# A change to a kernel

A Trainium2 kernel in raw Bass. Each change is traced through the code before it is run; then its result is given, and at the end why.

## The inputs

The reference program's inputs, by name, type and shape:

~~~text
x: float32 [12500, 128]
src: int32 [412500]
dst: int32 [412500]
edge_attr_50: float32 [412500, 50]
edge_weight: float32 [412500]
L0_gnn_W1: float32 [128, 128]
L0_gnn_b1: float32 [128]
L0_gnn_W2: float32 [128, 128]
L0_gnn_b2: float32 [128]
L1_gnn_lin1_w: float32 [128, 128]
L1_gnn_nn_w1: float32 [128, 50]
L1_gnn_nn_b1: float32 [128]
L1_gnn_nn_w2: float32 [128, 128]
L1_gnn_nn_b2: float32 [128]
L1_gnn_lin2_w: float32 [128, 128]
L1_gnn_lin2_b: float32 [128]
~~~

## The kernel

This version passes the check below. Parts that the changes do not touch are left out, as marked.

~~~python
from contextlib import ExitStack
import concourse.bass as bass
from concourse import mybir
D = 128
P = 128
N = 12500
E = 412500
GAUSS = 50
UNIT = 512
G = UNIT // P
UNITS = -(-N // UNIT)
NPAD = UNITS * UNIT
SUB = 8
HALF = SUB // 2
HE = HALF * P
TE = SUB * P
T = -(-E // TE)
EPAD = T * TE
NGRP = -(-T // P)
WIN = 42
KEEP = 3 * WIN
MAXJOBS = T * (-(-N // WIN))
LN_EPS = 1e-5
CREDIT = 4
# ... lines 25 to 30 left out
PARTS = 4
PT = -(-T // PARTS)
PART_COLS = PT * SUB
TURN = 3
SLOTS = TURN * PT
PART_ROWS = SLOTS * BLOCK
TABLES = 2
# ... lines 38 to 44 stand in the diff
PAIRS = NB + SUB
PLAN_STEPS = 9
assert SUMMING % 2 == 0 and TABLE_TILES % 2 == 0
assert PT * TE // BLOCK + NB < SLOTS and NB < PT
def edge_network_kernel(nc, x_rows, x_cols, src_cols, dst_cols, w_cols, dst_rows,
                        attr_cols, W1, b1, W2, b2, lin1T, nn1T, nn2T, nnb2, lin2T, lin2b, out):
    f32, i32, i16, bf16 = mybir.dt.float32, mybir.dt.int32, mybir.dt.int16, mybir.dt.bfloat16
# ... lines 52 to 54 left out
    ds = bass.ds
    ctx = ExitStack()
    with ctx:
        def sb(name, shape, dt):
            return ctx.enter_context(nc.sbuf_tensor(name, shape, dt))
        def sem(name):
            return ctx.enter_context(nc.semaphore(name))
# ... lines 62 to 73 stand in the diff
        meta = sb("meta", [P, T * SUB, 2], f32)
        base = sb("base", [P, T + 1], i32)
        basef = sb("basef", [P, T], f32)
        nwin = sb("nwin", [P, T + 1], i32)
        ident = sb("ident", [P, P], f32)
        lower = sb("lower", [P, P], bf16)
        ones16 = sb("ones16", [P, P], bf16)
# ... lines 81 to 89 left out
        pidx = sb("pidx", [P, 1], f32)
        spare_rows = sb("spare_rows", [P, SUB], f32)
        half_pi = sb("half_pi", [P, 1], f32)
        eps = sb("eps", [P, 1], f32)
        ones3 = sb("ones3", [P, P], bf16)
        bias3 = {n: sb(f"bias3_{n}", [P, HE], bf16) for n in ("b2", "nnb2", "lin2b")}
        zero = sb("zero", [P, 4 * RW], f32)
        zero16 = sb("zero16", [P, P], bf16)
        ends = sb("ends", [P, PARTS * PT], i32)
        tail = sb("tail", [P, 1], i32)
        slot_node = sb("slot_node", [P, PARTS * SLOTS + TURN], i32)
        slot_row = sb("slot_row", [P, PARTS * SLOTS + TURN], i32)
        w_sb = {n: sb(f"w_{n}", [P, D], f32) for n in ("W1", "W2", "lin1T", "nn2T", "lin2T")}
        nn1 = sb("nn1", [P, D], f32)
        b1c = sb("b1c", [P, 1], f32)
        bank = [ctx.enter_context(nc.psum_tensor(f"bank{i}", [P, 512], f32)) for i in range(8)]
        aggT = sb("aggT", [D, NPAD + P], f32)
        x_loaded = sem("x_loaded")
        gathered = [sem(f"gathered{s}") for s in range(SUB)]
        landed = [[sem(f"landed{k}_{h}") for h in range(2)] for k in range(2)]
        with ExitStack() as c0:
# ... lines 111 to 122 left out
            src_cols_in, dst_cols_in, w_in = sem("src_cols_in"), sem("dst_cols_in"), sem("w_in")
# ... lines 124 to 127 left out
            s_dv, parted, bucketed, turns_done, env_steps = (
                sem(n) for n in ("window_steps", "src_parted", "bucketed", "turns_done", "envelope_steps"))
            g = [min(P, T - P * i) for i in range(NGRP)]
            COLS = T * SUB
            bucket_i = aggT[:, 0:COLS].bitcast(i32)
            place_i = aggT[:, COLS:2 * COLS].bitcast(i32)
# ... lines 134 to 136 left out
            with nc.Block() as block:
                @block.sync
                def _(sp):
                    for i in range(NGRP):
                        sp.dma_start(rows_i[0:g[i], i, :], dst_rows[P * i:P * i + g[i], :]).then_inc(dst_in[i], 16)
                    sp.dma_start(wgt[:, :], w_cols).then_inc(w_in, 16)
# ... lines 143 to 146 left out
                    sp.dma_start(base[:, 0:T], base_d[0:T, :].rearrange("t o -> o t").broadcast_to([P, T])).then_inc(s_tab, 16)
                    sp.dma_start(nwin[:, 0:T], nwin_d[0:T, :].rearrange("t o -> o t").broadcast_to([P, T])).then_inc(s_tab, 16)
                    for i in range(NGRP):
                        sp.wait_ge(dst_half, i + 1)
                        sp.dma_start(dst16[P * i:P * i + g[i], :], rows_h[0:g[i], i, :]).then_inc(s_st, 16)
                    sp.wait_ge(s_st, 16 * NGRP)
# ... lines 153 to 159 stand in the diff
                    act.dma_start(nn1[0:GAUSS + 1, :], nn1T).then_inc(nn1_in, 16)
                    act.dma_start(dst_i, dst_cols).then_inc(dst_cols_in, 16)
                    for i in range(NGRP):
                        act.wait_ge(dst_in[i], 16)
                        nc.scalar.activation(rows_h[0:g[i], i, :], rows_i[0:g[i], i, :], ACT.Copy).then_inc(dst_half, 1)
                    act.wait_ge(dst_cols_in, 16)
                    nc.scalar.activation(dstf[:, :], dst_i, ACT.Copy)
                    act.wait_ge(parted, 1)
                    nc.scalar.activation(bucket16[:, :], bucket_i, ACT.Copy).then_inc(bucketed, 1)
                    act.wait_ge(parted, 2)
# ... lines 170 to 179 left out
                def _(pool):
# ... lines 181 to 222 left out
                    for i, n in enumerate(("b2", "nnb2", "lin2b")):
                        for k in range(3):
                            pool.dma_start(bias3[n][k:k + 1, :], bpart[0:1, k, i, :, :].rearrange("o a d -> o (a d)")).then_inc(s_b3, 16)
                    pool.wait_ge(s_b3, 16 * 9)
                    for s in range(SUB):
                        pool.wait_ge(gathered[s], 16)
                @block.vector
                def _(dve):
# ... lines 231 to 236 stand in the diff
                    hi, mid, lo = (bpart[0:1, k, :, 0, :] for k in range(3))
                    dve.tensor_copy(hi, brow[:, :, :]).then_inc(s_split, 1)
# ... lines 239 to 245 left out
                    dve.tensor_copy(bpart[:, :, :, 1:4, :].rearrange("o k i a d -> o (k i) a d"),
                                    bpart[:, :, :, 0:1, :].rearrange("o k i a d -> o (k i) a d")
                                    .broadcast_to([1, 9, 3, D])).then_inc(s_split, 1)
# ... lines 249 to 255 left out
                    dve.tensor_scalar(span_f[:, :], most[:, :], (WIN - 1) / 2, 1.0 / WIN, ALU.subtract, ALU.mult).then_inc(s_dv, 1)
                    dve.wait_ge(s_dv, 2 * NGRP + 2)
                    dve.tensor_single_scalar(span_f[:, :], span_f[:, :], MAGIC, ALU.add).then_inc(s_dv, 1)
# ... lines 259 to 266 stand in the diff
                    dve.tensor_scalar(turned, turned, MAGIC, -2 * CUTOFF, ALU.subtract, ALU.mult).then_inc(turns_done, 1)
                    dve.wait_ge(turns_done, 2)
                    dve.tensor_tensor(turned, wgt[:, :], turned, ALU.add).then_inc(turns_done, 1)
                    dve.wait_ge(s_pool, 18)
                    for k in range(3):
                        dve.tensor_scalar(past[:, k:k + 1], pidx[:, :], float(WIN * (k + 1)), -float(WIN) if k < 2 else -float(2 * NPAD),
                                          ALU.is_ge, ALU.mult).then_inc(past_set, 1)
                    for k in range(3):
                        dve.wait_ge(past_set, 3 + k)
                        dve.tensor_tensor(pidx[:, :], pidx[:, :], past[:, k:k + 1], ALU.add).then_inc(past_set, 1)
# ... lines 277 to 282 left out
        with ExitStack() as c1:
            def sb1(name, shape, dt):
                return c1.enter_context(nc.sbuf_tensor(name, shape, dt))
            with ExitStack() as c2:
                def sb2(name, shape, dt):
                    return c2.enter_context(nc.sbuf_tensor(name, shape, dt))
                gidx = [sb2(f"gidx{h}", [P, HALF], i32) for h in range(2)]
# ... lines 290 to 296 left out
                attr = sb2("attr", [P, 2, HE], f32)
                soft1 = [sb2(f"soft1_{h}", [P, HE], f32) for h in range(2)]
                hid = sb2("hid", [P, 2, HE], f32)
                cnt_i, blocks_i = sb2("bucket_rows_i", [P, 1], i32), sb2("bucket_blocks_i", [P, 1], i32)
                blocks, next_row = sb2("bucket_blocks", [P, P], f32), sb2("next_row", [P, 1], f32)
                at_or_past, used = sb2("at_or_past", [P, SLOTS], bf16), sb2("used_rows", [P, SLOTS], f32)
                turns_f = sb2("turns_f", [P, 2], f32)
                weights_in = sem("weights_in")
                gidx_ready = [sem(f"gidx_ready{h}") for h in range(2)]
                summed, onehot_ready, fixed_set = sem("summed"), sem("onehot_ready"), sem("fixed_set")
                flushed, rel_set, passed, passed_sp = sem("flushed"), sem("rel_set"), sem("passed_pool"), sem("passed_sp")
# ... lines 308 to 314 left out
                attr_padded, attr_in = sem("attr_padded"), sem("attr_in")
                z1_set, abs1, exp1, ln1, hid_set = (sem(n) for n in ("z1_set", "abs1", "exp1", "ln1", "hid_set"))
                hid_st = sem("hid_stored")
                blocks_cleared = sem("blocks_cleared")
                parts = [(q, q * PT, min((q + 1) * PT, T)) for q in range(PARTS)]
                def made(k, h):
                    return 2 * k + h + 1
                def taken_up(k, h):
                    return 2 * k + h + 3
                with nc.Block() as block:
                    @block.sync
                    def _(sp):
                        sp.dma_start(aggT[:, 0:NPAD], x_cols).then_inc(x_loaded, 16)
                        for n, v in (("W1", W1), ("W2", W2), ("lin1T", lin1T), ("nn2T", nn2T), ("lin2T", lin2T)):
                            sp.dma_start(w_sb[n][:, :], v).then_inc(weights_in, 16)
                        sp.dma_start(b1c[:, :], b1).then_inc(weights_in, 16)
                        def store_hidden(t):
# ... lines 332 to 360 stand in the diff
                            nc.scalar.activation(soft1[h][:, :], bank[2 + h][:, :], ACT.Abs).then_inc(abs1, 1)
                            act.wait_ge(abs1, made(t, h))
                            nc.scalar.activation(soft1[h][:, :], soft1[h][:, :], ACT.Exp, scale=-1.0).then_inc(exp1, 1)
                            act.wait_ge(exp1, made(t, h))
# ... lines 365 to 383 stand in the diff
                    def _(pool):
                        jobs = TileTable(pool, "pool0", nwin)
                        with pool.Fori(0, T) as t:
                            windows = jobs.windows()
                            with pool.Fori(0, windows):
                                j = jobs.number()
                                for s in range(SUB):
# ... lines 391 to 397 stand in the diff
                                        bass.IndirectOffsetOnAxis(ap=gidx[s // HALF][:, s % HALF:s % HALF + 1], axis=0),
                                    ).then_inc(gathered[s], 16)
                                jobs.step()
                    @block.tensor
                    def _(pe):
# ... lines 403 to 411 left out
                        nc.tensor.matmul(bank[0][:, 0:WIN], lower[:, :], zero16[:, 0:WIN], start=True, stop=True).then_inc(summed, SUB)
                        for h in range(2):
                            nc.tensor.matmul(bank[2 + h][:, :], ident[:, :], zero[:, 0:HE], start=True, stop=True).then_inc(z1_set, 1)
                        pe.sem_inc(counted, 1)
                        jobs = TileTable(pe, "pe0", nwin)
                        for q, first, past_last in parts:
                            plan_part(q)
                            with pe.Fori(first, past_last) as t:
                                windows = jobs.windows()
# ... lines 421 to 424 left out
                                for s in range(SUB):
                                    ins = nc.tensor.matmul(in_tile, ones16[:, :], oha[:, s, :], start=(s == 0), stop=(s == SUB - 1))
# ... lines 427 to 444 left out
                    def _(dve):
# ... lines 446 to 458 left out
                        def hidden(t, h):
# ... lines 460 to 462 left out
                        def plan_part(q):
# ... lines 464 to 483 left out
                            at = slice(q * SLOTS, (q + 1) * SLOTS)
# ... lines 485 to 496 left out
                        for q, first, past_last in parts:
                            plan_part(q)
                            with dve.Fori(first, past_last) as t:
# ... lines 500 to 505 left out
                                windows = jobs.windows()
                                with dve.Fori(0, windows):
                                    j = jobs.number()
                                    node = jobs.first_node()
# ... lines 510 to 512 left out
                                    for s in range(SUB):
                                        ins = dve.tensor_scalar(onehot[:, s, :], cols[:, 0:WIN], rel[:, s:s + 1], wgt[:, ds(here + s, 1)],
# ... lines 515 to 538 left out
                                if q + 1 < PARTS:
                                    dve.wait_ge(bucket_counts, NB + t)
                                    count_bucket(dve, counts, bucket16, cols, hits, q + 1, t - first).then_inc(bucket_counts, 1)
# ... lines 542 to 553 left out
                        dve.tensor_single_scalar(tail[:, :], turns_f[:, 1:2], MAGIC, ALU.subtract)
            layer0_nodes(nc, sem, sb1, aggT, x_rows, x1_d, h1_parts, w_sb, b1c, bias3, ones3, ident, eps, zero, spare, bank, landed)
# ... lines 556 to 562 stand in the diff
def done(c, h):
# ... lines 564 to 569 stand in the diff
class TileTable:
    def __init__(self, engine, name, nwin, base=None):
        self.engine, self.nwin, self.base = engine, nwin, base
        self.job, self.count, self.next_count, self.node, self.next_node = (
            engine.alloc_register(f"{name}_{r}") for r in ("job", "count", "next_count", "node", "next_node"))
        engine.reg_mov(self.job, 0)
# ... lines 576 to 578 left out
    def windows(self):
        self.engine.reg_mov(self.count, self.next_count)
        if self.base is not None:
            self.engine.reg_mov(self.node, self.next_node)
        return self.engine.snap(self.count, min_val=1, max_val=-(-N // WIN))
    def number(self):
        return self.engine.snap(self.job, min_val=0, max_val=MAXJOBS)
    def first_node(self):
        return self.engine.snap(self.node, min_val=0, max_val=NPAD - WIN)
    def read_ahead(self, t):
        self.engine.reg_load(self.next_count, self.nwin[0:1, bass.ds(t + 1, 1)])
        if self.base is not None:
            self.engine.reg_load(self.next_node, self.base[0:1, bass.ds(t + 1, 1)])
    def step(self):
        self.engine.reg_add(self.job, self.job, 1)
        if self.base is not None:
            self.engine.reg_add(self.node, self.node, WIN)
class RowTable:
    def __init__(self, engine, name):
        self.engine = engine
        self.sent = [engine.alloc_register(f"{name}_sent{b}") for b in range(2)]
        for b in range(2):
            engine.reg_mov(self.sent[b], 0)
    def number(self, b):
        return self.engine.snap(self.sent[b], min_val=0, max_val=MAXJOBS)
    def step(self, b):
        self.engine.reg_add(self.sent[b], self.sent[b], 1)
# ... lines 606 to 619 stand in the diff
                             mybir.AluOpType.is_equal, mybir.AluOpType.add, accum_out=counts[:, bass.ds(b, 1)])
def prime(engine, spare, semaphore, zero):
    engine.dma_start(spare, zero[0:1, 0:16]).then_inc(semaphore, 16)
def wait_apart(engine, semaphore, value, passed):
    engine.wait_ge(semaphore, value)
    engine.sem_inc(passed, 1)
# ... lines 626 to 674 left out
def layer0_nodes(nc, sem, sbuf, aggT, x_rows, x1_d, h1_parts, w_sb, b1c, bias3, ones3, ident, eps, zero, spare, bank, landed):
    f32, bf16, i32 = mybir.dt.float32, mybir.dt.bfloat16, mybir.dt.int32
# ... lines 677 to 684 left out
    hid, std_set, x1T_set, h1_set, high_set, mid_set = (sem(f"n_{n}") for n in ("hid", "std", "x1T", "h1", "high", "mid"))
# ... lines 686 to 690 left out
    with nc.Block() as block:
        @block.sync
        def _(sp):
# ... lines 694 to 713 left out
        def _(pe):
# ... lines 715 to 727 left out
            def turn(c, h):
# ... lines 729 to 731 left out
                for g in range(G):
                    ins = nc.tensor.transpose(bank[4 + k][:, g * P:g * P + P], x1[k][:, g, :], ident[:, :])
                ins.then_inc(turned, 1)
            def linear(c, h):
# ... lines 736 to 738 left out
                for g in range(G):
                    ins = nc.tensor.matmul(bank[6 + k][:, g * P:g * P + P], x1T[k][:, g * P:g * P + P], w_sb["lin1T"][:, :],
# ... lines 741 to 747 left out
        def _(act):
# ... lines 749 to 763 left out
            def take_h1(c, h):
                k = h % 2
                act.wait_ge(lin, done(c, h))
                act.wait_ge(rest_set, freed(c, h))
                nc.scalar.activation(h1[k][:, :, :], bank[6 + k][:, :].rearrange("p (g d) -> p g d", g=G),
                                     ACT.Copy).then_inc(h1_set, 1)
                act.wait_ge(parts_stored[k], 16 * (turns(c, h) + 1))
                act.wait_ge(h1_set, done(c, h))
                nc.scalar.activation(parts[k][:, :, 0, :], h1[k][:, :, :], ACT.Copy).then_inc(high_set, 1)
                act.wait_ge(rest_set, done(c, h))
                nc.scalar.activation(parts[k][:, :, 2, :], rest[k][:, :, :], ACT.Copy).then_inc(mid_set, 1)
# ... lines 775 to 783 left out
        def _(pool):
# ... lines 785 to 792 left out
        def _(dve):
# ... lines 794 to 800 left out
            def norm(c, h):
                k = h % 2
                dve.wait_ge(std_set, done(c, h))
                dve.wait_ge(x1_stored[k], 16 * (turns(c, h) + 1))
                wait_apart(dve, turned, freed(c, h), passed)
                layer_norm_rows(dve, steps, passed, c, h, y[k], mean_var[k], std[k], rstd[k], x1[k])
            def second_part(c, h):
                k = h % 2
                dve.wait_ge(high_set, done(c, h))
                dve.wait_ge(parts_set, freed(c, h))
                dve.tensor_tensor(rest[k][:, :, :], h1[k][:, :, :], parts[k][:, :, 0, :], ALU.subtract).then_inc(rest_set, 1)
            def third_part(c, h):
                k = h % 2
                dve.wait_ge(mid_set, done(c, h))
                dve.wait_ge(rest_set, done(c, h))
                dve.tensor_tensor(parts[k][:, :, 1, :], rest[k][:, :, :], parts[k][:, :, 2, :], ALU.subtract).then_inc(parts_set, 1)
            for s in (rest_set, parts_set):
                dve.sem_inc(s, CREDIT)
# ... lines 819 to 843 stand in the diff
    hot_set, summed1, added = (sem(n) for n in ("hot_set", "summed1", "added"))
    alone = PT + BEHIND
    most_pairs = (PARTS * PT - SUMMING) // 2
    pairs = SUMMING // 2
    def room(sent):
        return 16 * HALF * (sent + 1)
# ... lines 850 to 855 left out
    with nc.Block() as block:
        @block.sync
        def _(sp):
# ... lines 859 to 892 stand in the diff
                    wait_apart(sp, summed1, first_slot(c, k), passed_sp)
                sp.dma_start(block_rows[k][:, :, :, :].rearrange("p u g d -> p u (g d)"),
# ... lines 895 to 915 stand in the diff
                with sp.Fori(first, past_last) as c:
                    for k in range(2):
                        tile_beside_sums(c, k, sorted_d[tables[k]])
            for b in range(2):
                for h in range(2):
                    wait_apart(sp, landed[b][h], room(sent.number(b)), passed_sp)
            with sp.Fori(0, tail_pairs(sp)) as c:
                for k in range(2):
                    find_blocks(*following(c + pairs, k))
                    load_blocks(*following(c + pairs, k), sorted_d[TABLES - 1])
# ... lines 926 to 957 stand in the diff
                    pe.wait_ge(hot_set, first_slot(c, k) + u + 1)
                    for s in range(HALF):
# ... lines 960 to 974 stand in the diff
                for k in range(2):
                    sum_turn(c + pairs, k)
        @block.scalar
        def _(act):
            jobs = TileTable(act, "act1", nwin)
            sent = RowTable(act, "act1")
            def softplus_2(j, h):
                act.wait_ge(z2_set, done(j, h))
                act.wait_ge(filt_set, freed(j, h))
                nc.scalar.activation(soft2[h][:, :], bank[2 + h][:, :], ACT.Abs).then_inc(abs2, 1)
                act.wait_ge(abs2, done(j, h))
                nc.scalar.activation(soft2[h][:, :], soft2[h][:, :], ACT.Exp, scale=-1.0).then_inc(exp2, 1)
                act.wait_ge(exp2, done(j, h))
                nc.scalar.activation(soft2[h][:, :], soft2[h][:, :], ACT.Ln, bias=0.5, scale=0.5).then_inc(ln2, 1)
# ... lines 989 to 995 stand in the diff
                    j = jobs.number()
                    softplus_2(j, 0)
                    put_meta(b, 0, here)
                    jobs.read_ahead(t)
                    softplus_2(j, 1)
                    put_meta(b, 1, here)
                    jobs.step()
                    sent.step(b)
# ... lines 1004 to 1013 stand in the diff
            sent = RowTable(pool, "pool1")
            def scatter(j, b, h, table):
                pool.wait_ge(sidx_set, done(j, h))
                pool.wait_ge(meta_set, done(j, h))
                for s in range(HALF):
                    if s == 0:
                        wait_apart(pool, msg_set, done(j, h), passed)
                    else:
                        pool.sem_inc(passed, 1)
                    pool.indirect_dma_start(table, bass.IndirectOffsetOnAxis(ap=sidx[b][h][:, s:s + 1], axis=0),
                                            rows[b][h][:, s, :], None).then_inc(landed[b][h], 16)
            def windows_of(t, b, table):
                windows = jobs.windows()
                with pool.Fori(0, windows):
                    j = jobs.number()
                    scatter(j, b, 0, table)
                    jobs.read_ahead(t)
                    scatter(j, b, 1, table)
# ... lines 1032 to 1038 stand in the diff
        @block.vector
        def _(dve):
# ... lines 1041 to 1050 stand in the diff
                dve.wait_ge(off_set, 4 * j + 1)
                dve.tensor_tensor(off[:, :], off[:, :], off[:, :], ALU.mult).then_inc(off_set, 1)
                dve.wait_ge(off_set, 4 * j + 3)
                dve.scalar_tensor_tensor(aside[:, :], off[:, :], WIN * WIN / 4, away[:, :], ALU.is_gt, ALU.mult).then_inc(off_set, 1)
            def message(j, b, h, here):
                dve.wait_ge(ln2, done(j, h))
                dve.wait_ge(msg_set, freed(j, h))
                dve.scalar_tensor_tensor(filt[h][:, :], bank[2 + h][:, :], 0.0, soft2[h][:, :], ALU.max, ALU.add).then_inc(filt_set, 1)
                dve.wait_ge(off_set, 4 * j + 4)
# ... lines 1060 to 1073 stand in the diff
                dve.wait_ge(rel_set, t + j0 + 1)
                dve.tensor_single_scalar(lowest[:, :], basef[:, ds(t, 1)], (WIN - 1) / 2, ALU.add)
                dve.tensor_tensor(rel0[:, :], pidx[:, :], basef[:, ds(t, 1)], ALU.add).then_inc(rel_set, 1)
# ... lines 1077 to 1083 stand in the diff
                    message(j, b, 1, here)
                    dve.tensor_single_scalar(lowest[:, :], lowest[:, :], float(WIN), ALU.add)
                    dve.tensor_single_scalar(rel0[:, :], rel0[:, :], float(WIN), ALU.add).then_inc(rel_set, 1)
                    jobs.step()
                    sent.step(b)
            def hot_block(c, k, u):
# ... lines 1090 to 1092 left out
                dve.tensor_tensor(hot[u][:, :, :], cols[:, :].rearrange("p (o n) -> p o n", o=1).broadcast_to([P, HALF, P]),
                                  block_rows[k][:, u, :, D:D + 1].broadcast_to([P, HALF, P]), ALU.is_equal).then_inc(hot_set, 1)
            def add_turn(c, k):
                for u in range(TURN):
                    dve.reg_load(nodes[u], slot_node[0:1, ds(first_slot(c, k) + u, 1)])
                for u in range(TURN):
                    at = dve.snap(nodes[u], min_val=0, max_val=NPAD)
                    dve.wait_ge(summed1, first_slot(c, k) + u + 1 + TURN)
                    dve.wait_ge(added, first_slot(c, k) + u + TURN)
                    dve.tensor_tensor(aggT[:, ds(at, P)], aggT[:, ds(at, P)], sums[u][:, 0:P], ALU.add).then_inc(added, 1)
# ... lines 1103 to 1111 stand in the diff
                    dve.memset(rows[b][h][:, :, D + 1:RW], 0.0)
            in_pairs(dve, 0, alone, windows_of)
            for u in range(TURN):
# ... lines 1115 to 1121 stand in the diff
                    add_turn(c + pairs, k)
def layer1_nodes(nc, sem, sbuf, x1_d, aggT, lin2T, bias3, ones3, ident, eps, zero, spare, bank, out):
    f32 = mybir.dt.float32
    ALU, ACT = mybir.AluOpType, mybir.ActivationFunctionType
    two = lambda name, shape: [sbuf(f"f_{name}{k}", shape, f32) for k in range(2)]
    x1, y, o = (two(n, [P, G, D]) for n in ("x1", "y", "o"))
# ... lines 1128 to 1135 left out
    with nc.Block() as block:
        @block.sync
        def _(sp):
# ... lines 1139 to 1144 left out
        def _(pe):
            def linear(u):
# ... lines 1147 to 1149 left out
                for g in range(G):
                    at = u * UNIT + g * P
                    ins = nc.tensor.matmul(bank[2 + k][:, g * P:g * P + P], aggT[:, at:at + P], lin2T[:, :],
# ... lines 1153 to 1158 left out
        def _(act):
# ... lines 1160 to 1174 left out
        def _(pool):
# ... lines 1176 to 1185 left out
        def _(dve):
# ... lines 1187 to 1207 left out
    x, src, dst, attr, w = (np.asarray(a) for a in (x, src, dst, edge_attr_50, edge_weight))
# ... lines 1209 to 1214 left out
    at = np.zeros((1 + GAUSS, EPAD), attr.dtype)
    at[0] = 1
# ... lines 1217 to 1221 left out
    ins = {
        "x_rows": xp, "x_cols": tr(xp), "src_cols": cols(src), "dst_cols": cols(dst), "w_cols": cols(w),
        "dst_rows": dst.reshape(T, TE), "attr_cols": at,
        "W1": np.asarray(L0_gnn_W1), "b1": np.asarray(L0_gnn_b1).reshape(D, 1), "W2": np.asarray(L0_gnn_W2),
        "b2": row(L0_gnn_b2), "lin1T": tr(L1_gnn_lin1_w),
        "nn1T": np.concatenate([row(L1_gnn_nn_b1), tr(L1_gnn_nn_w1)]), "nn2T": tr(L1_gnn_nn_w2),
# ... lines 1228 to 1235 left out
~~~

## The check

Each version is built for the chip and then run in the instruction-level simulator with its race detector on. The run must end, and the outputs must be finite and agree with the reference within bounds. A version can fail by a data race, a semaphore race, a deadlock, NaN or inf, wrong values, a read of memory that it has not written, or a refusal by the build. The simulator fills memory that was never written with NaN and refuses most reads of bytes that still belong to an earlier tile.

## Change 1, to the kernel above

~~~diff
--- before.py
+++ after.py
@@ -38,7 +38,7 @@
 TABLE_PARTS = PARTS // TABLES
 TABLE_TILES = TABLE_PARTS * PT
 TABROWS = TABLE_PARTS * PART_ROWS
-BEHIND = 4
+BEHIND = 6
 SPIN = 6
 SPIN0 = 3
 SUMMING = T - PT - BEHIND
@@ -62,12 +62,12 @@
         dst16 = nc.dram_tensor("dst16", [T, TE], i16, kind="Internal").ap()
         base_d = nc.dram_tensor("base_d", [NGRP * P, 1], i32, kind="Internal").ap()
         nwin_d = nc.dram_tensor("nwin_d", [NGRP * P, 1], i32, kind="Internal").ap()
-        hid_d = nc.dram_tensor("hidden", [T + 1, 2, P, HE], f32, kind="Internal").ap()
+        hid_d = nc.dram_tensor("hidden", [T + 2, 2, P, HE], f32, kind="Internal").ap()
         x1_d = nc.dram_tensor("x1_d", [NPAD, D], f32, kind="Internal").ap()
         h1_parts = nc.dram_tensor("h1_parts", [NPAD, 3 * D], bf16, kind="Internal").ap()
         spare = nc.dram_tensor("spare", [32, 16], f32, kind="Internal").ap()
         sorted_d = [nc.dram_tensor(f"sorted_messages{k}", [TABROWS + TE, RW], f32, kind="Internal").ap() for k in range(TABLES)]
-        srci = sb("srci", [P, T * SUB], i32)
+        srci = sb("srci", [P, (T + 1) * SUB], i32)
         dstf = sb("dstf", [P, T * SUB], f32)
         wgt = sb("wgt", [P, T * SUB], f32)
         rank = sb("rank", [P, T * SUB], f32)
@@ -153,7 +153,7 @@
                     sp.wait_ge(s_tab, 32)
                 @block.scalar
                 def _(act):
-                    act.dma_start(srci[:, :], src_cols).then_inc(src_cols_in, 16)
+                    act.dma_start(srci[:, 0:COLS], src_cols).then_inc(src_cols_in, 16)
                     for i, v in enumerate((b2, nnb2, lin2b)):
                         act.dma_start(brow[0:1, i, :], v).then_inc(s_brow, 16)
                     act.wait_ge(padded, 5)
@@ -231,6 +231,7 @@
                     dve.memset(least[:, :], 0).then_inc(cleared, 1)
                     dve.memset(most[:, :], 0).then_inc(cleared, 1)
                     dve.memset(slot_node[:, PARTS * SLOTS:], NPAD)
+                    dve.memset(srci[:, T * SUB:], 0)
                     dve.memset(slot_row[:, PARTS * SLOTS:], 0)
                     dve.wait_ge(cleared, 2)
                     dve.wait_ge(s_brow, 48)
@@ -259,8 +260,8 @@
                     dve.wait_ge(s_dv, 2 * NGRP + 3)
                     dve.tensor_single_scalar(most[:, :], span_f[:, :], MAGIC - 1, ALU.subtract).then_inc(s_win, 1)
                     dve.wait_ge(src_cols_in, 16)
-                    dve.tensor_single_scalar(bucket_i, srci[:, :], 7, ALU.arith_shift_right).then_inc(parted, 1)
-                    dve.tensor_single_scalar(place_i, srci[:, :], P - 1, ALU.bitwise_and).then_inc(parted, 1)
+                    dve.tensor_single_scalar(bucket_i, srci[:, 0:COLS], 7, ALU.arith_shift_right).then_inc(parted, 1)
+                    dve.tensor_single_scalar(place_i, srci[:, 0:COLS], P - 1, ALU.bitwise_and).then_inc(parted, 1)
                     dve.wait_ge(w_in, 16)
                     dve.tensor_scalar(turned, wgt[:, :], 1.0 / (2 * CUTOFF), MAGIC, ALU.mult, ALU.add).then_inc(turns_done, 1)
                     dve.wait_ge(turns_done, 1)
@@ -332,29 +333,30 @@
                             wait_apart(sp, hid_set, taken_up(t, 1), passed_sp)
                             sp.dma_start(hid_d[ds(t, 1), :, :, :].rearrange("o h p e -> p (o h) e"), hid[:, :, :]).then_inc(hid_st, 16)
                         prime(sp, spare[16:17, :], hid_st, zero)
-                        sp.wait_ge(attr_padded, 1)
                         end = sp.alloc_register("sp0_end")
                         for k in range(TABLES):
                             with sp.Fori(k * TABLE_TILES, min((k + 1) * TABLE_TILES, T)) as t:
-                                wait_apart(sp, z1_set, made(t, 1), passed_sp)
-                                sp.dma_start(attr[0:GAUSS + 1, :, :].rearrange("a h e -> a (h e)"), attr_cols[:, ds(t * TE, TE)]).then_inc(attr_in, 16)
                                 store_hidden(t)
                                 wait_apart(sp, ends_ready, t + 1, passed_sp)
                                 sp.reg_load(end, ends[0:1, ds(t, 1)])
                                 row = sp.snap(end, min_val=0, max_val=TABROWS - BLOCK)
                                 sp.dma_start(sorted_d[k][ds(row, BLOCK), :].rearrange("(p g) d -> p (g d)", p=P), zero[:, :]).then_inc(blocks_cleared, 16)
                         store_hidden(T)
+                        sp.dma_start(hid_d[T + 1, :, :, :].rearrange("h p e -> p h e"), hid[:, :, :]).then_inc(hid_st, 16)
                         for q in range(PARTS):
                             sp.reg_load(end, ends[0:1, q * PT + NB:q * PT + NB + 1])
                             row = sp.snap(end, min_val=0, max_val=TABROWS - BLOCK)
                             sp.dma_start(sorted_d[q // TABLE_PARTS][ds(row, 2 * BLOCK), :].rearrange("(k p g) d -> p k (g d)", k=2, p=P),
                                          zero[:, :].rearrange("p (o e) -> p o e", o=1).broadcast_to([P, 2, 4 * RW])).then_inc(blocks_cleared, 16)
-                        sp.wait_ge(hid_st, 16 * (T + 2))
+                        sp.wait_ge(hid_st, 16 * (T + 3))
                         sp.wait_ge(blocks_cleared, 16 * (T + PARTS))
                         sp.wait_ge(weights_in, 16 * 6)
                         sp.wait_ge(x_loaded, 16)
                     @block.scalar
                     def _(act):
+                        def load_attributes(t):
+                            act.wait_ge(z1_set, made(t, 1))
+                            act.dma_start(attr[0:GAUSS + 1, :, :].rearrange("a h e -> a (h e)"), attr_cols[:, ds(t * TE, TE)]).then_inc(attr_in, 16)
                         def soft_1(t, h):
                             act.wait_ge(z1_set, made(t, h))
                             act.wait_ge(hid_set, made(t, h))
@@ -365,19 +367,22 @@
                             nc.scalar.activation(soft1[h][:, :], soft1[h][:, :], ACT.Ln, bias=0.5, scale=0.5).then_inc(ln1, 1)
                         nc.scalar.preload_act_table_set("natural_log_exp_and_others")
                         jobs = TileTable(act, "act0", nwin)
+                        def copy_indices(t, h):
+                            for s in range(HALF * h, HALF * h + HALF):
+                                act.wait_ge(gathered[s], 16 * (jobs.number() + 1))
+                            nc.scalar.activation(gidx[h][:, :], srci[:, ds(t * SUB + HALF * h, HALF)],
+                                                 ACT.Copy).then_inc(gidx_ready[h], 1)
+                        copy_indices(0, 0)
+                        act.wait_ge(attr_padded, 1)
                         with act.Fori(0, T) as t:
-                            windows = jobs.windows()
-                            with act.Fori(0, windows):
-                                j = jobs.number()
-                                jobs.read_ahead(t)
-                                for h in range(2):
-                                    for s in range(HALF * h, HALF * h + HALF):
-                                        act.wait_ge(gathered[s], 16 * (j + 1))
-                                    nc.scalar.activation(gidx[h][:, :], srci[:, ds(t * SUB + HALF * h, HALF)],
-                                                         ACT.Copy).then_inc(gidx_ready[h], 1)
+                            copy_indices(t, 1)
+                            with act.Fori(0, jobs.windows()):
                                 jobs.step()
-                            for h in range(2):
-                                soft_1(t, h)
+                            jobs.read_ahead(t)
+                            soft_1(t, 0)
+                            copy_indices(t + 1, 0)
+                            load_attributes(t)
+                            soft_1(t, 1)
                         for h in range(2):
                             soft_1(T, h)
                     @block.gpsimd
@@ -391,7 +396,7 @@
                                     if s == HALF + 1:
                                         jobs.read_ahead(t)
                                     if s % HALF == 0:
-                                        pool.wait_ge(gidx_ready[s // HALF], j + 1)
+                                        pool.wait_ge(gidx_ready[s // HALF], t + 1)
                                     wait_apart(pool, summed, SUB * j + s + 1, passed)
                                     pool.indirect_dma_start(
                                         xg[s][:, :], None, x_rows,
@@ -556,7 +561,7 @@
         with ExitStack() as c4:
             layer1_edges(nc, sem, lambda n, s, d: c4.enter_context(nc.sbuf_tensor(n, s, d)), dst16, hid_d,
                          h1_parts, sorted_d, dstf, rank, meta, cols, basef, base, nwin, pidx, spare_rows,
-                         ones3, landed, bias3, w_sb["nn2T"], bank, aggT, slot_node, slot_row, tail)
+                         ones3, landed, bias3, w_sb["nn2T"], wgt, bank, aggT, slot_node, slot_row, tail)
         with ExitStack() as c6:
             layer1_nodes(nc, sem, lambda n, s, d: c6.enter_context(nc.sbuf_tensor(n, s, d)), x1_d, aggT, w_sb["lin2T"],
                          bias3, ones3, ident, eps, zero, spare, bank, out)
@@ -564,6 +569,8 @@
     return 2 * c + h + CREDIT + 1
 def freed(c, h):
     return 2 * c + h + CREDIT - 1
+def freed_in_set(n, h):
+    return 2 * n + h + CREDIT - 1
 def spin(nc, unread, ones3, bias3, times):
     for _ in range(times):
         nc.tensor.matmul(unread[:, :], ones3[:, :], bias3["b2"][:, :], start=True, stop=True)
@@ -606,14 +613,14 @@
 def in_pairs(engine, first, past_last, tile):
     if first % 2:
         with engine.Fori(first, first + 1) as t:
-            tile(t, 1)
+            tile(t, 1, first // 2)
     even = first + first % 2
     with engine.Fori(0, (past_last - even) // 2) as c:
         for b in range(2):
-            tile(c * 2 + (even + b), b)
+            tile(c * 2 + (even + b), b, c + even // 2)
     if past_last % 2:
         with engine.Fori(past_last - 1, past_last) as t:
-            tile(t, 0)
+            tile(t, 0, past_last // 2)
 def count_bucket(dve, counts, bucket16, cols, hits, q, b):
     first, past_last = q * PART_COLS, min((q + 1) * PART_COLS, T * SUB)
     return dve.tensor_scalar(hits[:, 0:past_last - first], bucket16[:, first:past_last], cols[:, bass.ds(b, 1)], 0.0,
@@ -819,25 +826,25 @@
             dve.sem_inc(steps, 2 * LN_STEPS)
             in_turn(dve, (2, residual), (0, third_part), (2, norm), (1, second_part))
 def layer1_edges(nc, sem, sbuf, dst16, hid_d, h1_parts, sorted_d, dstf, rank, meta, cols, basef, base, nwin,
-                 pidx, spare_rows, ones3, landed, bias3, nn2T, bank, aggT, slot_node, slot_row, tail):
+                 pidx, spare_rows, ones3, landed, bias3, nn2T, wgt, bank, aggT, slot_node, slot_row, tail):
     f32, i32, i16, bf16 = mybir.dt.float32, mybir.dt.int32, mybir.dt.int16, mybir.dt.bfloat16
     ALU, ACT, ds = mybir.AluOpType, mybir.ActivationFunctionType, bass.ds
-    hid = sbuf("e_hid", [P, 2, HE], f32)
+    hid = [wgt[:, TE * b:TE * b + TE].rearrange("p (h e) -> p h e", h=2) for b in range(2)]
     soft2 = [sbuf(f"soft2_{h}", [P, HE], f32) for h in range(2)]
     filt = [sbuf(f"filt{h}", [P, HE], f32) for h in range(2)]
     rows = [[sbuf(f"rows{b}_{h}", [P, HALF, RW], f32) for h in range(2)] for b in range(2)]
     sidx = [[sbuf(f"sidx{b}_{h}", [P, HALF], i32) for h in range(2)] for b in range(2)]
-    dstb, ohT = sbuf("dstb", [P, TE], i16), sbuf("ohT", [P, TE], bf16)
-    h1w = sbuf("h1w", [P, D], bf16)
+    dstb, ohT = ([sbuf(f"{n}{b}", [P, TE], dt) for b in range(2)] for n, dt in (("dstb", i16), ("ohT", bf16)))
+    h1w = [sbuf(f"h1w{b}", [P, D], bf16) for b in range(2)]
     rel0, lowest = sbuf("rel0", [P, 1], f32), sbuf("lowest", [P, 1], f32)
     off, away, aside = (sbuf(n, [P, SUB], f32) for n in ("off", "away", "aside"))
     block_rows = [sbuf(f"block_rows{k}", [P, TURN, HALF, RW], f32) for k in range(2)]
     hot = [sbuf(f"hot{u}", [P, HALF, P], f32) for u in range(TURN)]
     sums = [bank[0], bank[1], bank[6]]
-    hid_in = sem("hid_in")
-    dstb_in, h1w_in = sem("dstb_in"), sem("h1w_in")
-    z2_set, taken, abs2, exp2, ln2 = (sem(n) for n in ("z2_set", "taken_set", "abs2", "exp2", "ln2"))
-    oh_set, filt_set, msg_set, meta_set, sidx_set = (sem(n) for n in ("oh_set", "filt_set", "msg_set", "meta_set", "sidx_set"))
+    hid_in, dstb_in, h1w_in, oh_set, taken = ([sem(f"{n}{b}") for b in range(2)]
+                                              for n in ("hid_in", "dstb_in", "h1w_in", "oh_set", "taken_set"))
+    z2_set, abs2, exp2, ln2 = (sem(n) for n in ("z2_set", "abs2", "exp2", "ln2"))
+    filt_set, msg_set, meta_set, sidx_set = (sem(n) for n in ("filt_set", "msg_set", "meta_set", "sidx_set"))
     off_set, rel_set, zeros_set = sem("off_set"), sem("rel1_set"), sem("zeros_set")
     passed, passed_sp = sem("e_passed_pool"), sem("e_passed_sp")
     block_in = [sem(f"block_in{k}") for k in range(2)]
@@ -859,34 +866,20 @@
             jobs = TileTable(sp, "sp1", nwin, base)
             at = sp.alloc_register("sp1_turn_row")
             sent = RowTable(sp, "sp1")
-            begun = [[sp.alloc_register(f"sp1_begun{b}_{k}") for k in range(4)] for b in range(2)]
-            def load_hidden(t):
-                for b in range(2):
-                    sp.reg_mov(begun[b][3], begun[b][2])
-                    sp.reg_mov(begun[b][2], begun[b][1])
-                    sp.reg_mov(begun[b][1], begun[b][0])
-                    sp.reg_mov(begun[b][0], sent.sent[b])
-                j = jobs.number()
-                wait_apart(sp, z2_set, freed(j, 1), passed_sp)
-                sp.dma_start(hid[:, :, :], hid_d[ds(t + 1, 1), :, :, :].rearrange("o h p e -> p (o h) e")).then_inc(hid_in, 16)
             def load_windows(t, b):
                 windows = jobs.windows()
                 with sp.Fori(0, windows):
-                    j = jobs.number()
+                    n = sent.number(b)
                     node = jobs.first_node()
-                    wait_apart(sp, oh_set, j + 1, passed_sp)
-                    sp.dma_start(dstb[:, :], dst16[ds(t, 1), :].broadcast_to([P, TE])).then_inc(dstb_in, 16)
-                    wait_apart(sp, taken, freed(j, 1), passed_sp)
-                    sp.dma_start(h1w[0:KEEP, :], h1_parts[ds(node, WIN), :].rearrange("r (k d) -> k r d", k=3)).then_inc(h1w_in, 16)
+                    wait_apart(sp, oh_set[b], n + 1, passed_sp)
+                    sp.dma_start(dstb[b][:, :], dst16[ds(t, 1), :].broadcast_to([P, TE])).then_inc(dstb_in[b], 16)
+                    wait_apart(sp, taken[b], freed_in_set(n, 1), passed_sp)
+                    sp.dma_start(h1w[b][0:KEEP, :], h1_parts[ds(node, WIN), :].rearrange("r (k d) -> k r d", k=3)).then_inc(h1w_in[b], 16)
                     jobs.read_ahead(t)
                     jobs.step()
                     sent.step(b)
             def find_blocks(c, k):
                 sp.reg_load(at, slot_row[0:1, ds(first_slot(c, k), 1)])
-            def written():
-                for b in range(2):
-                    for h in range(2):
-                        wait_apart(sp, landed[b][h], room(sp.snap(begun[b][3], min_val=0, max_val=MAXJOBS)), passed_sp)
             def load_blocks(c, k, table, used=True):
                 row = sp.snap(at, min_val=0, max_val=TABROWS - TURN * BLOCK)
                 if used:
@@ -895,21 +888,14 @@
                              table[ds(row, TURN * BLOCK), :].rearrange("(u p g) d -> p u (g d)", u=TURN, p=P)).then_inc(block_in[k], 16)
             def tile_beside_sums(c, k, table):
                 t = c * 2 + (alone + k)
-                load_hidden(t)
                 load_windows(t, (alone + k) % 2)
                 find_blocks(*following(c, k))
-                written()
                 load_blocks(*following(c, k), table)
-            def tile_alone(t, b):
-                load_hidden(t)
+            def tile_alone(t, b, n):
                 load_windows(t, b)
-            for b in range(2):
-                for k in range(4):
-                    sp.reg_mov(begun[b][k], 0)
-            sp.wait_ge(zeros_set, 1)
+            sp.wait_ge(zeros_set, 2)
             in_pairs(sp, 0, alone, tile_alone)
             find_blocks(0, 0)
-            written()
             load_blocks(0, 0, sorted_d[0], used=False)
             change = TABLE_TILES // 2 - 1
             for first, past_last, tables in ((0, change, (0, 0)), (change, change + 1, (0, 1)), (change + 1, pairs, (1, 1))):
@@ -926,32 +912,37 @@
         @block.tensor
         def _(pe):
             jobs = TileTable(pe, "pe1", nwin)
-            def second_layer(t, j, h):
+            used = RowTable(pe, "pe1")
+            def second_layer(b, n, j, h):
                 pe.wait_ge(filt_set, freed(j, h))
                 nc.tensor.matmul(bank[2 + h][:, :], ones3[:, :], bias3["nnb2"][:, :], start=True, stop=False)
-                pe.wait_ge(hid_in, 16 * (t + 1))
+                pe.wait_ge(hid_in[b], 16 * (n + 1))
                 for s in range(HALF):
-                    ins = nc.tensor.matmul(bank[2 + h][:, s * P:s * P + P], hid[:, h, s * P:s * P + P], nn2T[:, :],
+                    ins = nc.tensor.matmul(bank[2 + h][:, s * P:s * P + P], hid[b][:, h, s * P:s * P + P], nn2T[:, :],
                                            start=False, stop=(s == HALF - 1))
                 ins.then_inc(z2_set, 1)
-            def take_h1(j, h):
-                pe.wait_ge(oh_set, j + 2)
-                pe.wait_ge(h1w_in, 16 * (j + 1))
+            def take_h1(b, j, h):
+                pe.wait_ge(oh_set[b], used.number(b) + 2)
+                pe.wait_ge(h1w_in[b], 16 * (used.number(b) + 1))
                 pe.wait_ge(msg_set, freed(j, h))
                 for s in range(HALF):
                     at = h * HE + s * P
-                    ins = nc.tensor.matmul(bank[4 + h][:, s * P:s * P + P], ohT[:, at:at + P], h1w[:, :], start=True, stop=True)
-                ins.then_inc(taken, 1)
-            def windows_of(t):
+                    ins = nc.tensor.matmul(bank[4 + h][:, s * P:s * P + P], ohT[b][:, at:at + P], h1w[b][:, :], start=True, stop=True)
+                ins.then_inc(taken[b], 1)
+            def windows_of(t, b, n):
                 windows = jobs.windows()
                 with pe.Fori(0, windows):
                     j = jobs.number()
-                    second_layer(t, j, 0)
-                    second_layer(t, j, 1)
+                    second_layer(b, n, j, 0)
+                    second_layer(b, n, j, 1)
                     jobs.read_ahead(t)
-                    take_h1(j, 0)
-                    take_h1(j, 1)
+                    take_h1(b, j, 0)
+                    take_h1(b, j, 1)
                     jobs.step()
+                    used.step(b)
+            def tile_alone(t, b, n):
+                windows_of(t, b, n)
+                spin(nc, bank[7], ones3, bias3, SPIN)
             def sum_turn(c, k):
                 for u in range(TURN):
                     pe.wait_ge(added, first_slot(c, k) + u + 1)
@@ -960,15 +951,13 @@
                         ins = nc.tensor.matmul(sums[u][:, 0:P], block_rows[k][:, u, s, 0:D], hot[u][:, s, :],
                                                start=(s == 0), stop=(s == HALF - 1))
                     ins.then_inc(summed1, 1)
-            for s in (z2_set, taken):
+            for s in (z2_set, *taken):
                 pe.sem_inc(s, CREDIT)
             pe.sem_inc(summed1, TURN)
-            with pe.Fori(0, alone) as t:
-                windows_of(t)
-                spin(nc, bank[7], ones3, bias3, SPIN)
+            in_pairs(pe, 0, alone, tile_alone)
             with pe.Fori(0, pairs) as c:
                 for k in range(2):
-                    windows_of(c * 2 + (alone + k))
+                    windows_of(c * 2 + (alone + k), (alone + k) % 2, c + (alone + k) // 2)
                     sum_turn(c, k)
                     spin(nc, bank[7], ones3, bias3, SPIN)
             with pe.Fori(0, tail_pairs(pe)) as c:
@@ -989,7 +978,10 @@
             def put_meta(b, h, here):
                 act.wait_ge(landed[b][h], room(sent.number(b)))
                 nc.scalar.activation(rows[b][h][:, :, D:D + 1], meta[:, ds(here + h * HALF, HALF), 0:1], ACT.Copy).then_inc(meta_set, 1)
-            def windows_of(t, b):
+            def load_hidden(t, b):
+                act.dma_start(hid[b][:, :, :], hid_d[ds(t + 1, 1), :, :, :].rearrange("o h p e -> p (o h) e")).then_inc(hid_in[b], 16)
+            def windows_of(t, b, n):
+                load_hidden(t + 1, 1 - b)
                 windows = jobs.windows()
                 here = act.snap(t * SUB, min_val=0, max_val=(T - 1) * SUB)
                 with act.Fori(0, windows):
@@ -1004,10 +996,12 @@
             nc.scalar.preload_act_table_set("natural_log_exp_and_others")
             for s in (abs2, exp2, ln2, meta_set):
                 act.sem_inc(s, CREDIT)
+            load_hidden(0, 0)
             in_pairs(act, 0, alone, windows_of)
             with act.Fori(0, pairs) as c:
                 for k in range(2):
-                    windows_of(c * 2 + (alone + k), (alone + k) % 2)
+                    windows_of(c * 2 + (alone + k), (alone + k) % 2, c + (alone + k) // 2)
+            act.wait_ge(hid_in[T % 2], 16 * (T // 2 + 1))
         @block.gpsimd
         def _(pool):
             jobs = TileTable(pool, "pool1", nwin)
@@ -1032,7 +1026,7 @@
                     jobs.step()
                     sent.step(b)
             for k in range(TABLES):
-                in_pairs(pool, k * TABLE_TILES, min((k + 1) * TABLE_TILES, T), lambda t, b: windows_of(t, b, sorted_d[k]))
+                in_pairs(pool, k * TABLE_TILES, min((k + 1) * TABLE_TILES, T), lambda t, b, n: windows_of(t, b, sorted_d[k]))
             for b in range(2):
                 for h in range(2):
                     pool.wait_ge(landed[b][h], room(sent.number(b)))
@@ -1041,10 +1035,10 @@
             jobs = TileTable(dve, "dve1", nwin)
             sent = RowTable(dve, "dve1")
             nodes = [dve.alloc_register(f"dve1_node{u}") for u in range(TURN)]
-            def one_hot(j):
-                dve.wait_ge(dstb_in, 16 * (j + 1))
-                dve.wait_ge(taken, freed(j, 1))
-                dve.tensor_single_scalar(ohT[:, :], dstb[:, :], rel0[:, 0:1], ALU.is_equal).then_inc(oh_set, 1)
+            def one_hot(b):
+                dve.wait_ge(dstb_in[b], 16 * (sent.number(b) + 1))
+                dve.wait_ge(taken[b], freed_in_set(sent.number(b), 1))
+                dve.tensor_single_scalar(ohT[b][:, :], dstb[b][:, :], rel0[:, 0:1], ALU.is_equal).then_inc(oh_set[b], 1)
             def find_rows(j, here):
                 dve.tensor_single_scalar(off[:, :], dstf[:, ds(here, SUB)], lowest[:, 0:1], ALU.subtract).then_inc(off_set, 1)
                 dve.tensor_tensor(away[:, :], rank[:, ds(here, SUB)], spare_rows[:, :], ALU.subtract).then_inc(off_set, 1)
@@ -1060,14 +1054,14 @@
                 dve.wait_ge(landed[b][h], room(sent.number(b)))
                 dve.tensor_tensor(sidx[b][h][:, :], rank[:, ds(here + h * HALF, HALF)], aside[:, h * HALF:(h + 1) * HALF],
                                   ALU.subtract).then_inc(sidx_set, 1)
-                dve.wait_ge(taken, done(j, h))
+                dve.wait_ge(taken[b], freed_in_set(sent.number(b), h) + 2)
                 dve.wait_ge(filt_set, done(j, h))
                 for s in range(HALF):
                     part = slice(s * D, (s + 1) * D)
                     ins = dve.scalar_tensor_tensor(rows[b][h][:, s, 0:D], filt[h][:, part], meta[:, ds(here + (h * HALF + s), 1), 1],
                                                    bank[4 + h][:, part], ALU.mult, ALU.mult)
                 ins.then_inc(msg_set, 1)
-            def windows_of(t, b):
+            def windows_of(t, b, n):
                 windows = jobs.windows()
                 j0 = jobs.number()
                 here = dve.snap(t * SUB, min_val=0, max_val=(T - 1) * SUB)
@@ -1077,7 +1071,7 @@
                 with dve.Fori(0, windows):
                     j = jobs.number()
                     dve.wait_ge(rel_set, t + j + 2)
-                    one_hot(j)
+                    one_hot(b)
                     find_rows(j, here)
                     jobs.read_ahead(t)
                     message(j, b, 0, here)
@@ -1103,9 +1097,10 @@
                     hot_block(*following(c, k), u)
             for s in (filt_set, msg_set, sidx_set):
                 dve.sem_inc(s, CREDIT)
-            for s in (oh_set, rel_set):
+            for s in (*oh_set, rel_set):
                 dve.sem_inc(s, 1)
-            dve.memset(h1w[:, :], 0.0).then_inc(zeros_set, 1)
+            for b in range(2):
+                dve.memset(h1w[b][:, :], 0.0).then_inc(zeros_set, 1)
             dve.memset(aggT[:, NPAD:NPAD + P], 0.0).then_inc(added, TURN)
             for b in range(2):
                 for h in range(2):
@@ -1115,7 +1110,7 @@
                 hot_block(0, 0, u)
             with dve.Fori(0, pairs) as c:
                 for k in range(2):
-                    windows_of(c * 2 + (alone + k), (alone + k) % 2)
+                    windows_of(c * 2 + (alone + k), (alone + k) % 2, c + (alone + k) // 2)
                     add_turn(c, k)
             with dve.Fori(0, tail_pairs(dve)) as c:
                 for k in range(2):
~~~

### Trace

**Step 1. Inventory in diff order.**
- `BEHIND` 4→6, which shifts `SUMMING`, `alone`, `pairs` and `most_pairs`.
- `hid_d` gains a row; `srci` gains 8 columns, zeroed by a DVE memset; its load and the reads for `bucket_i` and `place_i` are cut to `0:COLS`.
- SP, layer 0: the `attr_padded` wait, the `z1_set` wait and the `attr` load go. A store to `hid_d[T + 1]` is added and the `hid_st` total becomes T+3.
- ACT, layer 0: `load_attributes`, `copy_indices`; `gidx` is copied once per tile. Pool waits `gidx_ready` at `t + 1`.
- `wgt` is passed to layer 1; `freed_in_set` is added; `in_pairs` passes a third argument.
- Layer 1: `hid` lives in `wgt`, two buffers. `dstb`, `ohT`, `h1w` and the semaphores `hid_in`, `dstb_in`, `h1w_in`, `oh_set`, `taken` are doubled. SP loses `load_hidden`, `begun` and `written()`. ACT loads hidden rows.

**Step 2. Constants.** T = 403, PT = 101, TABLE_TILES = 202. SUMMING = 403−101−6 = 296, even, so the assert holds. `alone` = 107, `pairs` = 148, `most_pairs` = 54. 148+54 = 202 pairs, 404 turns; turn 404 starts at slot 1212 and `slot_row` has 4·303+3 = 1215 entries. The table change is at turn 202, reached at c = 100, k = 1 as `following`, and does not depend on `BEHIND`. The lines computing `tail` are left out.

**Step 3. Extra rows.** Layer 1 loads `hid_d[t+1]`; ACT prefetches tile t+1, so t = 402 reads row 404. The shape has 405 rows. Is row 404 written? `hid_d[T + 1, :, :, :]` is stored from `hid` after `store_hidden(T)` has passed its `hid_set` wait. `hid_st`: prime 1, T in the loop, 1, and 1 more = T+3, the waited total. `srci[:, T*SUB:]` is read by `copy_indices(t + 1, 0)` at t = 402; the memset in the earlier block writes it, and the DMA writes only `0:COLS`, so they are disjoint.

**Step 4. `gidx` in layer 0.** Prologue: job 0, `gathered[0..3]` ≥ 16, supplied by the prime that the previous block waits for. Then `gidx_ready0` = 1. t = 0: `copy_indices(0,1)` gives `gidx_ready1` = 1; pool needs `t + 1` = 1. After the inner loop job = windows of tile 0, and `copy_indices(1,0)` waits for 16·(job+1), so every gather reading `gidx[0]` has landed. Half 1 does likewise at the next trip. t = 200 has the same pattern. At t = 402 half 0 is filled with zeros that no gather reads.
Is `xg[s]` still protected between windows of one tile? Pool waits `summed` ≥ 8j+s+1, with prime 8, so window j−1's use is done, and that PE sum consumes the gathered data. The old per-window recopy is not needed.

**Step 5. `attr` on ACT.** `load_attributes(t)` waits `z1_set` ≥ 2t+2; with prime 2, both halves of tile t−1 have been read. `attr_padded` is waited before the loop. One load per tile keeps `attr_in` counting as before.

**Step 6. Can ACT block?** The order is soft_1(t,0), copy(t+1,0), load attr(t), soft_1(t,1). The copy waits for tile t's last half-0 gathers. With one window, these need only sums of tile t−1. With two windows they need PE to sum tile t's first window. If PE did z1(t) before its windows, it would wait for attr(t) and a cycle would form. PE's lines 427 to 444 are left out. The old ACT placed soft_1(t) after its window waits, which would itself cycle at three windows if z1 came first; that suggests z1 comes after. At 33 edges per node on average, 1024 sorted edges span about 31 nodes against WIN = 42, so one window is usual. No cycle is shown.

**Step 7. `hid` in `wgt`.** `wgt` holds 403·8 = 3224 columns; the two views use 2048. The printed layer-1 lines read `meta` for weights, never `wgt`. ACT starts loading hid[1−b] for t+1 at the start of tile t. Before that it passed `softplus_2` on every window of t−1, which waits `z2_set` done, so PE's last read of hid[1−b] is complete. Counts: tile 106 is set 0, n = 53; tile 107 set 1, n = 0+53; tile 108 set 0, n = 54; all equal t//2. PE waits 16·(n+1). Final ACT wait: hid_in[1] ≥ 16·202; tiles 1, 3, …, 403 number 202.

**Step 8. Per-set semaphores.** n is the window count in the set. `oh_set[b]` starts at 1: SP waits n+1, meaning n one-hots done, so `dstb[b]` is free; PE waits n+2. `taken[b]` starts at 4: freed_in_set(n,1) = 2n+4, so 2n takes are done and `ohT[b]`, `h1w[b]` are free. `message` waits 2n+h+5, exactly this window's half h. n = 0: 4 passes at once, then 5 and 6 need the takes. Each engine calls `step(b)` after the last use. The two `h1w` memsets give `zeros_set` 2, as SP waits; rows 126–127 thus stay zero.

**Step 9. Removal of `written()`.** Turn m of part q needs tiles through (q+1)·101−1, at most 100+m. What now orders scatters before the block read?
- After `load_windows(t)`, `taken[b]` shows the last window j' of tile t−2 taken.
- PE's `take_h1(b, j', 1)` waited `msg_set` ≥ 2j'+4, so all messages before j' are done.
- The messages of t−3 waited `landed` for its set, both halves, hence tile t−5 landed; those of t−4 cover t−6. Together, tiles ≤ t−5.

First load: turn 0 after t = 106 gives tiles ≤ 101, needed ≤ 100. Turn i+1 at t = i+107 gives ≤ i+102, needed ≤ i+101. At t = 402, turn 296 is in part 2 and needs ≤ 302. The tail still waits all of `landed`. `landed` counts full multiples for four scatters, issued only after earlier ones were awaited; the Trainium skill's DMA page says only the full count means the data landed. The chain closes with a tile to spare.

**Step 10. Blocking and space, layer 1.** SP at tile t needs the one-hot and takes of t−2, or for a further window those of tile t's own previous window, and `summed1` of the turn two back; no wait points forward. Space: +2048 +2048 +256 −4096 = +256 B, plus 32 B for `srci`; the total cannot be formed. The new operands are views of SBUF f32 or copies of existing forms. HWDGE loads from ACT do not cast.

**Step 11. Weighing.** No fault follows from the printed lines. The riskiest access is the `sorted_d` read without `written()`, closed by `dve.wait_ge(landed[b][h], room(sent.number(b)))` reaching SP through `msg_set` and `taken[b]`, with `BEHIND = 6`. The remaining doubt is the unseen PE order of step 6 and the unseen space total. The forecast is a pass.

Verdict before the run: it passes the check (chance of passing: 83 in 100).

### Result

The version passed the check. It also gave the right result on a Trainium2 chip.

## Why change 1 passed

A near version failed with a semaphore race:

~~~text
SemaphoreRace: The program ends on core 0 but no engine of the core is ordered after these semaphore increments. Wait for each on core 0 before the program ends (a plain Pool drain also waits for Pool's own DMAs):
  semaphore $193 hid_in1: Activation (I-4245) (incremented it to 3232)
~~~

From that version to this one:

~~~diff
--- before.py
+++ after.py
@@ -1002,4 +1002,5 @@
                 for k in range(2):
                     windows_of(c * 2 + (alone + k), (alone + k) % 2, c + (alone + k) // 2)
+            act.wait_ge(hid_in[T % 2], 16 * (T // 2 + 1))
         @block.gpsimd
         def _(pool):
~~~

The easiest place to break is the end of the ACT stream in layer 1. Each tile begins with `load_hidden(t + 1, 1 - b)`, so tile 402 starts a load for tile 403, which does not exist. T is 403, so this load goes into `hid[1]`. PE waits `pe.wait_ge(hid_in[b], 16 * (n + 1))` only for tiles 0 to 402. Its last wait on set 1 is for tile 401, n = 200, value 3216.

The odd tiles 1 to 403 number 202, so the last load raises `hid_in1` to 3232. The near version has no wait for that value, and its message names exactly this: `hid_in1`, an Activation instruction, "incremented it to 3232". The added line `act.wait_ge(hid_in[T % 2], 16 * (T // 2 + 1))` is index 1, value 16 · 202 = 3232. Set 0 needs nothing extra: tile 402 has n = 201, and PE itself waits 3232.

The deciding rule shows in the message: some engine must be ordered after every DMA's increment before the program ends. The source row 404 exists and is written, by the `T + 2` shape and the store to `hid_d[T + 1, :, :, :]`.

The trace in hindsight. The forecast was right. Step 7 decided it: it counted `hid_in[1]` to 16·202, but never said that no PE wait covers that last load, which is why the line is needed. Step 3 found the same prefetch and its row 404.

Recounted: 107 alone tiles, 148 pairs, tiles up to t−5 landed against the tiles needed, and `hid_st` at T+3 = 406 all hold.

Step 6 rested on left-out PE lines and on a guess about where z1 stands. Step 9 took the starting value of `landed` from unprinted lines. The result settles both for the simulated input, the unseen space total, and the removal of `written()` there. More windows per tile than the test has were not run.

To carry over. When a load is changed to prefetch one tile ahead, follow the last prefetch, which no consumer takes: check that its source exists and that some engine waits for its full semaphore count before the program ends.
